# Message gather of the edge superblocks: one superblock fetched row by row on the sync queue, with the round count, the order of the last superblocks and their slots rearranged

A Trainium2 kernel in raw Bass, reviewed for correctness before it was run.

## The reference

~~~python
import numpy as np
import jax
import jax.numpy as jnp
def _softmax(x, axis=-1):
    return jax.nn.softmax(x, axis=axis)
def _gelu(x):
    return jax.nn.gelu(x, approximate=True)
def _silu(x):
    return jax.nn.silu(x)
def _sigmoid(x):
    return jax.nn.sigmoid(x)
def _layernorm(x, axis=-1, eps=1e-05):
    m = jnp.mean(x, axis=axis, keepdims=True)
    v = jnp.var(x, axis=axis, keepdims=True)
    return (x - m) / jnp.sqrt(v + eps)
def _scatter_add(tgt, idx, src, axis=0):
    return tgt.at[idx].add(src)
def _segment_sum(src, seg, n):
    return jax.ops.segment_sum(src, seg, n)
kernel_name = 'mk_gnn_preln_d1_gnn_r8_4a04e2'
def setup_inputs(seed: int=0):
    np.random.seed(seed)
    _w = jnp.asarray
    def _rec_inputs():
        import jax
        import jax.numpy as jnp
        _gk = jax.random.key(seed)
        x = -0.0003713 + 1 * jax.random.normal(jax.random.fold_in(_gk, 1), (12500, 128), jnp.float32)
        src = jax.random.randint(jax.random.fold_in(_gk, 2), (200000,), 0, 12500, jnp.int32)
        dst = jnp.minimum((12500 * jax.random.uniform(jax.random.fold_in(_gk, 3), (200000,)) ** 2.0).astype(jnp.int32), 99999)
        _o = jnp.argsort(dst, stable=True)
        src = src[_o]
        dst = dst[_o]
        edge_type_4 = jax.random.randint(jax.random.fold_in(_gk, 12), (200000,), 0, 4, jnp.int32)
        return (x, src, dst, edge_type_4)
    x, src, dst, edge_type_4 = _rec_inputs()
    def _L0_gnn_setup():
        import jax, jax.numpy as jnp
        import numpy as np
        N_NODES = 12500
        N_EDGES = 75000
        IN_FEATS = 128
        OUT_FEATS = 128
        N_ETYPES = 4
        key = jax.random.key(seed)
        k_x, k_ei, k_et, k_w, k_b = jax.random.split(key, 5)
        x = jax.random.normal(k_x, (N_NODES, IN_FEATS), dtype=jnp.float32)
        edge_index = jax.random.randint(k_ei, (2, N_EDGES), 0, N_NODES, dtype=jnp.int64)
        edge_types = jax.random.randint(k_et, (N_EDGES,), 0, N_ETYPES, dtype=jnp.int64)
        W = jax.random.normal(k_w, (N_ETYPES, IN_FEATS, OUT_FEATS), dtype=jnp.float32) * (1.0 / np.sqrt(IN_FEATS))
        b = jax.random.normal(k_b, (N_ETYPES, OUT_FEATS), dtype=jnp.float32) * 0.01
        return {'x': x, 'edge_index': edge_index, 'edge_types': edge_types, 'W': W, 'b': b}
    _L0_gnn_all = _L0_gnn_setup()
    _L0_gnn_in = {k: v for k, v in _L0_gnn_all.items() if k in ('W', 'b')}
    del _L0_gnn_all
    return {'x': x, 'src': src, 'dst': dst, 'edge_type_4': edge_type_4, 'L0_gnn_W': _L0_gnn_in['W'], 'L0_gnn_b': _L0_gnn_in['b']}
def reference(x, src, dst, edge_type_4, L0_gnn_W, L0_gnn_b):
    import jax
    import jax.numpy as jnp
    def _L0_gnn_ref(x, edge_index, edge_types, W, b):
        import jax, jax.numpy as jnp
        import numpy as np
        N_NODES = 12500
        N_EDGES = 75000
        IN_FEATS = 128
        OUT_FEATS = 128
        N_ETYPES = 4
        N = x.shape[0]
        src, dst = (edge_index[0], edge_index[1])
        xs = x[src]
        msgs = jnp.zeros((xs.shape[0], W.shape[2]), dtype=x.dtype)
        for i in range(W.shape[0]):
            mask = (edge_types == i)[:, None]
            msgs = msgs + jnp.where(mask, xs @ W[i] + b[i], 0.0)
        out = jax.ops.segment_sum(msgs, dst, num_segments=N)
        return out
    edge_index = jnp.stack([src, dst])
    h = jnp.maximum(_layernorm(x, axis=-1), 0.0)
    x = x + _L0_gnn_ref(h, edge_index, edge_type_4, L0_gnn_W, L0_gnn_b)
    return x
_drawn_inputs = setup_inputs
def setup_inputs(seed=0):
    import zlib
    import numpy as np
    out = dict(_drawn_inputs(seed))
    spreads = {}
    factors = {'L0_gnn_b': 2.754}
    for name, (base, spread) in spreads.items():
        noise = np.random.default_rng([zlib.crc32(name.encode()), seed]).standard_normal(out[name].shape)
        drawn = base * np.exp(spread * noise) if base else spread * noise
        out[name] = jnp.asarray(drawn.astype(out[name].dtype))
    for name, factor in factors.items():
        out[name] = (out[name] * factor).astype(out[name].dtype)
    return out
~~~

## The kernel before

This version passed the check below.

Parts that the change does not touch are left out, as marked.

~~~python
import concourse.bass as bass
import numpy as np
from concourse import mybir
F32 = mybir.dt.float32
I32 = mybir.dt.int32
ALU = mybir.AluOpType
ACT = mybir.ActivationFunctionType
AX = mybir.AxisListType
P = 128
EPS = 1e-5
SB_TILES = 8
SLOTS = 5
BANKS = 4
LAG = 3
EARLY_SBS = 15
EARLY_ROUNDS = 2
NARROW_ROUNDS = 2
GROUP = 14
STATS_STEPS = 7
LATE_ROUNDS = 2
STORE = 4
Y_SLOTS = 7
EARLY_LEAD = 8
def gnn_program(nc, x, src, dst, etype, w, b, out, table):
    n_nodes, d = x.shape
    n_edges = src.shape[0]
    n_types = w.shape[0]
    ydim = n_types * d
    node_tiles = -(-n_nodes // P)
    full_node_tiles = n_nodes // P
    node_tail = n_nodes - full_node_tiles * P
    edge_tiles = -(-n_edges // P)
    full_edge_tiles = n_edges // P
    edge_tail = n_edges - full_edge_tiles * P
    groups = node_tiles // GROUP
    full_chunks = full_edge_tiles // P
    tail_rows = full_edge_tiles - full_chunks * P
    chunks = 2 * groups
    sb_per_chunk = P // SB_TILES
    full_sbs = edge_tiles // SB_TILES
    last_tiles = edge_tiles - full_sbs * SB_TILES
    rounds = (full_sbs - EARLY_SBS) // SLOTS
    early_tiles = EARLY_SBS * SB_TILES
    pad_dst = node_tiles * P - 1
    type_step = P
    late_sb = full_sbs - LATE_ROUNDS * SLOTS
    stores = -(-node_tiles // STORE)
    assert d == P and n_types * P == 512 and node_tiles % GROUP == 0 and GROUP % Y_SLOTS == 0 and GROUP % 2 == 0
    assert BANKS == LAG + 1 and SLOTS > LAG
    assert rounds * SLOTS + EARLY_SBS == full_sbs and last_tiles and edge_tail and node_tail
    assert full_node_tiles % GROUP == GROUP - 1 and full_chunks < chunks and early_tiles <= P and pad_dst >= n_nodes and node_tiles < type_step
    assert (stores - 1) * STORE < full_node_tiles
    def sb(name, shape, dt=F32):
        return nc.alloc_sbuf_tensor(name, shape, dt)
    def ps(name, shape):
        return nc.alloc_psum_tensor(name, shape, F32)
    def sem(name):
        return nc.alloc_semaphore(name)
    assert EARLY_SBS * EARLY_ROUNDS < rounds - LATE_ROUNDS and d == P
    acc = sb("acc", [P, node_tiles + 1, d])
    table_row = sb("table_row", [P, chunks, P], I32)
    dst_col = sb("dst_col", [P, chunks, P])
    ident = sb("ident", [P, P])
    node_iota = sb("node_iota", [P, P])
    scaled_iota = sb("scaled_iota", [P, P])
    own_tile = sb("own_tile", [P, P])
    next_tile = sb("next_tile", [P, P])
    cut = sb("cut", [1, 2], I32)
    key_iota = sb("key_iota", [P, n_types, P])
    w_sb = sb("w_sb", [d, n_types, d])
    eps = sb("eps", [P, 1])
    lists = sb("lists", [P, 3 * chunks, P], I32)
# ... lines 73 to 80 left out
    sbs = chunks * sb_per_chunk
    assert SLOTS * SB_TILES <= 3 * chunks
    bias = sb("bias", [P, ydim])
    stats = sb("stats", [P, GROUP, 6])
# ... lines 85 to 89 left out
    h_t = sb("h_t", [P, 2, P])
    stage = sb("stage", [P, Y_SLOTS * ydim + 4 * P])
    y = stage[:, 0:Y_SLOTS * ydim].rearrange("p (k f) -> p k f", f=ydim)
    index_f = stage[:, Y_SLOTS * ydim:Y_SLOTS * ydim + 4 * P].rearrange("p (m n) -> p m n", n=P)
    src_col = sb("src_col", [P, early_tiles], I32)
    type_col = sb("type_col", [P, early_tiles])
    key_col = sb("key_col", [P, early_tiles])
    early_x = sb("early_x", [P, early_tiles, d])
    flat_early = early_x[:, :, :].rearrange("p t f -> p (t f)")
    freed = NARROW_ROUNDS * SB_TILES
    e_stats = sb("e_stats", [P, SB_TILES, 6])
    e_mean_var = sb("e_mean_var", [P, SB_TILES, 2])
    e_std = sb("e_std", [P, SB_TILES])
    e_rstd = sb("e_rstd", [P, SB_TILES])
    e_shift = sb("e_shift", [P, SB_TILES])
    y_flat = stage[:, 0:Y_SLOTS * ydim]
    e_h = stage[:, 0:SB_TILES * d].rearrange("p (t f) -> p t f", f=d)
    key_end = SB_TILES * d + 4 * ydim
    key_onehot = stage[:, SB_TILES * d:key_end].rearrange("p (u t f) -> p u t f", u=2, t=2)
    late_keys = flat_early[:, 0:freed * d].rearrange("p (u t f) -> p u t f", u=2, t=2)
    key_homes = [key_onehot[:, 0, :, :], key_onehot[:, 1, :, :], late_keys[:, 0, :, :], late_keys[:, 1, :, :]]
    assert len(key_homes) == SB_TILES // 2 and freed * d == 4 * ydim
    early_onehot = stage[:, key_end:key_end + SB_TILES * P].rearrange("p (t n) -> p t n", n=P)
    assert key_end + SB_TILES * P <= Y_SLOTS * ydim + 4 * P
    type_mask = sb("type_mask", [P, SB_TILES, P])
    h_sums = bias[:, :].rearrange("f (t n) -> f t n", n=P)
    edge_counts = sb("edge_counts", [P, P])
    b_rows = sb("b_rows", [P, d])
    own_messages = sb("messages", [P, SLOTS - 1, SB_TILES, d])
    own_onehot = sb("onehot", [P, SB_TILES, P])
    shared = [lists[:, k * SB_TILES:(k + 1) * SB_TILES, :].bitcast(F32) for k in range(SLOTS)]
    messages = [own_messages[:, k, :, :] for k in range(SLOTS - 1)] + [shared[SLOTS - 1]]
    onehots = [own_onehot[:, :, :]] + shared[0:SLOTS - 1]
    ps_y = ps("ps_y", [P, 2, 512])
    ps_sum = ps("ps_sum", [P, BANKS, 512])
    ps_t = ps_sum[:, BANKS - 2:BANKS, :]
    ps_i = ps("ps_i", [P, 4, P])
    ps_node = ps("ps_node", [P, P])
    ps_mark = ps_y[0:1, 1, ydim - 1:ydim]
    release = ident[:, :].bitcast(mybir.dt.bfloat16)
    ps_key = ps_i[:, :, :].rearrange("p t n -> p (t n)")
    loaded_src0 = sem("loaded_src0")
    loaded_first = sem("loaded_first")
# ... lines 133 to 171 left out
    y_ready = sem("y_ready")
    y_stored = [sem(f"y_stored{k}") for k in range(Y_SLOTS)]
    slot_free = [sem(f"slot_free{k}") for k in range(SLOTS)]
    gathered = [sem(f"gathered{k}") for k in range(SLOTS)]
    early_gathered = sem("early_gathered")
    e_stats_taken = sem("e_stats_taken")
    e_mean_var_ready = sem("e_mean_var_ready")
    e_std_ready = sem("e_std_ready")
    e_rstd_ready = sem("e_rstd_ready")
    e_norm_ready = sem("e_norm_ready")
    e_h_ready = sem("e_h_ready")
    e_mask_ready = sem("e_mask_ready")
    e_used = sem("e_used")
    key_onehot_ready = sem("key_onehot_ready")
    key_onehot_free = sem("key_onehot_free")
    h_sums_ready = sem("h_sums_ready")
    onehot_ready = [sem(f"onehot_ready{half}") for half in range(2)]
    first_half_done = sem("first_half_done")
    pair_done = sem("pair_done")
    pair_added = sem("pair_added")
    stored = sem("stored")
    flat_ranges = ranges[:, :, :].rearrange("p c s -> p (c s)")
    flat_rows = table_row[:, :, :].rearrange("p c t -> p (c t)")
    flat_dst = dst_col[:, :, :].rearrange("p c t -> p (c t)")
    flat_acc = acc[:, :, :].rearrange("p n f -> p (n f)")
    flat_shift = shift[:, :, :].rearrange("p g n -> p (g n)")
    flat_rstd = rstd[:, :, :].rearrange("p g n -> p (g n)")
    w_flat = w_sb[:, :, :].rearrange("i t o -> i (t o)")
    table_rows = table.rearrange("n (t f) -> (n t) f", f=d)
    chunk_edges = P * P
    max_pairs = full_sbs * node_tiles + node_tiles
    def halves(tiles):
        return (0, -(-tiles // 2)), (-(-tiles // 2), tiles)
    def wait(eng, signal, value):
        if not isinstance(value, int) or value > 0:
            eng.wait_ge(signal, value)
    def load_windows(eng, s):
        reg = eng.alloc_register(f"{eng.engine.name}_windows_{nc.next_id()}")
        eng.reg_load([reg], flat_ranges[0:1, bass.ds(s * 4 + 3, 1)])
        return eng.snap(reg, min_val=1, max_val=node_tiles), [reg]
    def counter(eng, name, start=0):
        reg = eng.alloc_register(f"{eng.engine.name}_{name}")
        eng.reg_mov(reg, start)
        return reg, lambda: eng.snap(reg, min_val=start, max_val=max_pairs + start)
    def groups_of(eng, group):
        group(0, False)
        with eng.Fori(1, groups - 1) as g:
            group(g, False)
        group(groups - 1, True)
    with nc.Block() as block:
        @block.sync
        def _(sp):
            lists = ((src_rows, src), (type_rows, etype), (dst_rows, dst))
            def load_chunks(rows, dram, a, z, signal):
                sp.dma_start(rows[:, a:z, :], dram[a * chunk_edges:z * chunk_edges].rearrange("(c r e) -> r c e", r=P, e=P)
                             ).then_inc(signal, 16)
            load_chunks(src_rows, src, 0, 1, loaded_src0)
            load_chunks(src_rows, src, 1, 2, loaded_first)
            for rows, dram in lists[1:]:
                load_chunks(rows, dram, 0, 2, loaded_first)
            sp.wait_ge(pads_set, 3)
            for rows, dram in lists:
                load_chunks(rows, dram, 2, full_chunks, loaded_edges)
                at = full_chunks * chunk_edges
                sp.dma_start(rows[0:tail_rows, full_chunks, :],
                             dram[at:at + tail_rows * P].rearrange("(r e) -> r e", e=P)).then_inc(loaded_edges, 16)
                at += tail_rows * P
                sp.dma_start(rows[tail_rows:tail_rows + 1, full_chunks, 0:edge_tail],
                             dram[at:at + edge_tail].rearrange("(r e) -> r e", r=1)).then_inc(loaded_edges, 16)
            def sp_group(g, tiles):
                if tiles:
                    wait(sp, loaded_x_rest, g * 16)
                    at = (g + 2) * GROUP
                    sp.dma_start(flat_acc[:, bass.ds(at * d, tiles * d)].rearrange("p (n f) -> p n f", f=d),
                                 x[bass.ds(at * P, tiles * P), :].rearrange("(n p) f -> p n f", p=P)).then_inc(loaded_x_rest, 16)
                for i in range(GROUP):
                    n = g * GROUP + i
                    sp.wait_ge(y_ready, n + 3)
                    sp.dma_start(table[bass.ds(n * P, P), :], y[:, i % Y_SLOTS, :]).then_inc(y_stored[i % Y_SLOTS], 16)
            sp_group(0, GROUP)
            with sp.Fori(1, groups - 3) as g:
                sp_group(g, GROUP)
            sp_group(groups - 3, full_node_tiles % GROUP)
            with sp.Fori(groups - 2, groups) as g:
                sp_group(g, 0)
            sp.wait_ge(ranges_made, 1)
            sp.dma_start(ranges[:, :, :], ranges_by_chunk[:, :, :].rearrange("c s k -> c (s k)")).then_inc(ranges_ready, 16)
            with sp.Fori(0, stores - 1) as c:
                sp.wait_ge(settled, c + 2)
                sp.dma_start(out[bass.ds(c * (STORE * P), STORE * P), :].rearrange("(n p) f -> p n f", p=P),
                             flat_acc[:, bass.ds(c * (STORE * d), STORE * d)].rearrange("p (n f) -> p n f", f=d)).then_inc(stored, 16)
            sp.wait_ge(stored, (stores + 1) * 16)
        @block.gpsimd
        def _(pool):
            pool.memset(ident[:, :], 0.0).then_inc(consts, 1)
            pool.wait_ge(consts, 1)
            pool.affine_select(out=ident[:, :], in_=ident[:, :], compare_op=ALU.not_equal, fill=1.0,
                               base=0, pattern=[[-1, P]], channel_multiplier=1).then_inc(consts, 1)
            pool.iota(node_iota[:, :], pattern=[[1, P]], base=0, channel_multiplier=0,
                      allow_small_or_imprecise_dtypes=True).then_inc(consts, 1)
            pool.iota(key_iota[:, :, :], pattern=[[type_step * P, n_types], [1, P]], base=0, channel_multiplier=0,
                      allow_small_or_imprecise_dtypes=True).then_inc(consts, 1)
            pool.memset(own_tile[:, :], 1.0).then_inc(consts, 1)
            pool.wait_ge(consts, 5)
            pool.affine_select(out=own_tile[:, :], in_=own_tile[:, :], compare_op=ALU.is_ge, fill=0.0,
                               base=0, pattern=[[-1, P]], channel_multiplier=1).then_inc(consts, 1)
            pool.wait_ge(early_cols, 1)
            for t in range(early_tiles):
                products = t * node_tiles // early_tiles - EARLY_LEAD
                if products > 0:
                    pool.wait_ge(y_done, products + 2)
                pool.indirect_dma_start(early_x[:, t, :], None, x,
                                        bass.IndirectOffsetOnAxis(ap=src_col[:, t:t + 1], axis=0)).then_inc(early_gathered, 16)
            for k in range(Y_SLOTS):
                pool.wait_ge(y_stored[k], 16 * node_tiles // Y_SLOTS)
            pool.wait_ge(index_cols, groups + 1)
            pool.wait_ge(lohi_ready, 2 * groups)
            def gather(i, k, tiles=SB_TILES):
                wait(pool, slot_free[k], i)
                at = (EARLY_SBS + i * SLOTS + k) * SB_TILES
                for t in range(tiles):
                    rows = edge_tail if at + t == full_edge_tiles else P
                    pool.indirect_dma_start(
                        messages[k][0:rows, t, :], None, table_rows,
                        bass.IndirectOffsetOnAxis(ap=flat_rows[0:rows, at + t:at + t + 1], axis=0)).then_inc(gathered[k], 16)
            for i in range(rounds):
                for k in range(SLOTS):
                    gather(i, k)
            gather(rounds, 0, last_tiles)
        @block.scalar
        def _(act):
            def load_x(a, z, signal):
                act.dma_start(acc[:, a:z, :], x[a * P:z * P, :].rearrange("(n p) f -> p n f", p=P)).then_inc(signal, 16)
            load_x(0, GROUP, loaded_x[0])
            act.dma_start(w_sb[:, :, :], w.rearrange("t i o -> i t o")).then_inc(loaded_w, 16)
            act.dma_start(bias[:, :], b.rearrange("(a t) o -> a (t o)", a=1).broadcast_to([P, ydim])).then_inc(loaded_w, 16)
            load_x(GROUP, 2 * GROUP, loaded_x[1])
            act.wait_ge(dve_consts, 3)
            act.dma_start(acc[0:node_tail, full_node_tiles, :], x[full_node_tiles * P:n_nodes, :]).then_inc(loaded_x_tail, 16)
            act.dma_start(b_rows[0:n_types, :], b).then_inc(loaded_b, 16)
            def make_std(g):
                act.wait_ge(mean_var_ready, (g + 1) * GROUP)
                nc.scalar.activation(std[:, g, :] if isinstance(g, int) else std[:, bass.ds(g, 1), :].rearrange("p a n -> p (a n)"),
                                     mean_var[:, :, 1], ACT.Sqrt,
                                     bias=eps[:, 0:1]).then_inc(std_ready, 1)
            def make_h(n, k):
                act.wait_ge(h_transposed, n)
# ... lines 319 to 329 left out
            def act_group(g, last):
                for i in range(GROUP):
# ... lines 332 to 339 left out
                    nc.scalar.copy(h_t[:, i % 2, :], ps_t[:, i % 2, 0:P]).then_inc(h_t_ready, 1)
                    if i == STATS_STEPS + 2 and not last:
                        make_std(g + 1)
                index_columns(g)
            groups_of(act, act_group)
            act.wait_ge(ranges_ready, 16)
            pair_reg, pair = counter(act, "early_pair")
            with act.Fori(0, EARLY_SBS) as i:
                act.wait_ge(e_mean_var_ready, (i + 1) * SB_TILES)
                nc.scalar.activation(e_std[:, :], e_mean_var[:, :, 1], ACT.Sqrt, bias=eps[:, 0:1]).then_inc(e_std_ready, 1)
                act.wait_ge(e_norm_ready, i + 1)
                act.wait_ge(e_used, i + 1)
                for t in range(SB_TILES):
                    nc.scalar.activation(e_h[:, t, :], flat_early[:, bass.ds((i * SB_TILES + t) * d, d)], ACT.Relu,
# ... lines 354 to 364 left out
            act.wait_ge(windows_summed, 1)
            cut_reg = act.alloc_register("act_settled")
            act.reg_load([cut_reg], cut[0:1, 1:2])
            with act.Fori(0, act.snap(cut_reg, min_val=1, max_val=stores)):
                act.sem_inc(settled, 1)
            act.wait_ge(windows_summed, 2)
            act.sem_inc(settled, stores)
            act.dma_start(out[(stores - 1) * STORE * P:full_node_tiles * P, :].rearrange("(n p) f -> p n f", p=P),
                          acc[:, (stores - 1) * STORE:full_node_tiles, :]).then_inc(stored, 16)
            act.dma_start(out[full_node_tiles * P:n_nodes, :], acc[0:node_tail, full_node_tiles, :]).then_inc(stored, 16)
        @block.vector
        def _(dve):
            nc.vector.memset(eps[:, :], EPS).then_inc(dve_consts, 1)
            nc.vector.memset(acc[:, full_node_tiles:node_tiles + 1, :], 0.0).then_inc(dve_consts, 1)
            nc.vector.memset(b_rows[:, :], 0.0).then_inc(dve_consts, 1)
            nc.vector.memset(type_mask[:, :, :], 0.0).then_inc(mask_cleared, 1)
# ... lines 381 to 385 left out
            dve.wait_ge(early_transposed, 1)
            nc.vector.tensor_copy(src_col[:, :], ps_i[:, 0, 0:early_tiles]).then_inc(early_cols, 1)
            dve.wait_ge(loaded_first, 3 * 16)
            nc.vector.tensor_copy(early_f[:, 1, :], type_rows[:, 0, :]).then_inc(early_f_ready, 1)
# ... lines 390 to 403 left out
            def index_to_f32(g, part):
# ... lines 405 to 411 left out
                elif part == 1:
                    nc.vector.tensor_scalar(index_f[:, 2:4, :], dst_rows[:, two, :], 1.0 / P, None, ALU.mult).then_inc(index_f_ready, 1)
                else:
                    nc.vector.tensor_reduce(lohi[:, part - 2, two], dst_rows[:, two, :], AX.X,
# ... lines 416 to 424 left out
            def dve_group(g, last):
# ... lines 426 to 431 left out
                for i in range(GROUP):
# ... lines 433 to 440 left out
                    if joined:
                        dve.wait_ge(stats_taken, (g + 1) * GROUP + joined[-1] + 1)
                    wait(dve, y_stored[i % Y_SLOTS], (g * (GROUP // Y_SLOTS) + i // Y_SLOTS) * 16)
                    dve.wait_ge(y_done, n + 3)
                    nc.vector.tensor_tensor(y[:, i % Y_SLOTS, :], ps_y[:, i % 2, :], bias[:, :], ALU.add).then_inc(y_ready, 1)
                    for m in joined:
                        join_stats(m)
# ... lines 448 to 465 left out
            nc.vector.tensor_scalar_add(ranges_by_chunk[:, :, 3], ranges_by_chunk[:, :, 0], 1.0).then_inc(ranges_made, 1)
            nc.vector.memset(ps_sum[:, :, 0:d], 0.0).then_inc(pair_added, 1)
            dve.wait_ge(early_transposed, 2)
            nc.vector.tensor_copy(type_col[:, :], ps_i[:, 0, 0:early_tiles]).then_inc(own_steps, 1)
            dve.wait_ge(own_steps, 8)
            dve.wait_ge(index_cols, groups + 1)
            dve.wait_ge(consts, 6)
            nc.vector.scalar_tensor_tensor(out=key_col[:, :], in0=type_col[:, :], scalar=float(type_step),
                                           in1=dst_col[:, 0, 0:early_tiles], op0=ALU.mult, op1=ALU.add).then_inc(own_steps, 1)
            nc.vector.tensor_scalar(scaled_iota[:, :], node_iota[:, :], 1.0 / P, None, ALU.mult).then_inc(masks, 1)
            nc.vector.tensor_scalar(key_iota[:, :, :], key_iota[:, :, :], 1.0 / P, None, ALU.mult).then_inc(masks, 1)
            nc.vector.tensor_scalar(next_tile[:, :], own_tile[:, :], -1.0, 1.0, ALU.mult, ALU.add).then_inc(masks, 1)
            dve.wait_ge(own_steps, 9)
            dve.wait_ge(ranges_ready, 16)
            for k in range(Y_SLOTS):
                dve.wait_ge(y_stored[k], 16 * node_tiles // Y_SLOTS)
            nc.vector.tensor_reduce(cut[:, 0:1], flat_ranges.rearrange("p (s k) -> p s k", k=4)[:, late_sb - LAG:, 2], AX.X, ALU.min
                                    ).then_inc(cut_steps, 1)
            dve.wait_ge(cut_steps, 1)
            nc.vector.tensor_scalar(cut[:, 0:1], cut[:, 0:1], STORE.bit_length() - 1, None, ALU.arith_shift_right).then_inc(cut_steps, 1)
            dve.wait_ge(cut_steps, 2)
            nc.vector.tensor_scalar_add(cut[:, 1:2], cut[:, 0:1], 1.0).then_inc(cut_ready, 1)
            dve.wait_ge(early_gathered, 16 * early_tiles)
            dve.sem_inc(key_onehot_free, 4)
            dve.wait_ge(h_ready, node_tiles)
            dve.wait_ge(mask_cleared, 1)
            dve.wait_ge(masks, 3)
# ... lines 493 to 501 left out
            def add_sums(low, bank, signal):
# ... lines 503 to 507 left out
                for n, mine in enumerate((own_tile, next_tile)):
                    rows = flat_acc[:, bass.ds(at + n * d, d)]
                    ins = nc.vector.scalar_tensor_tensor(out=rows, in0=sums, scalar=mine[:, bass.ds(place, 1)], in1=rows,
                                                         op0=ALU.mult, op1=ALU.add)
                ins.then_inc(signal, 1)
            def pairs_needed():
                return dve.snap(needed_reg, min_val=1, max_val=max_pairs + LAG)
            def make_onehot(s, home, tiles, tile, needed):
                for half, (a, z) in enumerate(halves(tiles)):
                    dve.wait_ge(pair_done if half else first_half_done, needed)
                    nc.vector.scalar_tensor_tensor(
                        out=home[:, a:z, :],
# ... lines 520 to 523 left out
            def next_pair(q):
# ... lines 525 to 530 left out
                dve.reg_add(pair_reg, pair_reg, 1)
            def superblock(s, home, tiles, keys=0):
                windows_reg = dve.alloc_register(f"dve_windows_{nc.next_id()}")
                dve.reg_load([place_reg, tile_reg, windows_reg], flat_ranges[0:1, bass.ds(s * 4 + 1, 3)])
# ... lines 535 to 539 left out
                with dve.Fori(0, windows):
# ... lines 541 to 545 left out
                    if keys:
                        nc.vector.scalar_tensor_tensor(out=ps_i[:, :, :], in0=node_iota[:, :].unsqueeze(1).broadcast_to([P, n_types, P]),
                                                       scalar=node_iota[:, bass.ds(place, 1)], in1=key_iota[:, :, :],
                                                       op0=ALU.is_lt, op1=ALU.add).then_inc(key_places_made, 1)
                    dve.wait_ge(places_made, q)
                    make_onehot(s, home, tiles, tile, needed)
                    if keys:
                        p = early_count()
                        dve.wait_ge(key_places_made, p + 1)
                        for u in range(tiles // 2):
                            dve.wait_ge(key_onehot_free, p * (tiles // 2) + (u + 5 - keys))
                            nc.vector.scalar_tensor_tensor(
                                out=key_homes[u % keys],
# ... lines 559 to 570 left out
            def finish_windows():
                last = pair()
                for n in range(LAG):
                    dve.wait_ge(pair_done, last + n)
                    dve.wait_ge(pair_added, last)
                    wait(dve, last_window_added, n)
                    add_sums(low_regs[LAG - 1 - n], bass.ds((last + (1 + n)) % BANKS, 1), last_window_added)
                dve.wait_ge(last_window_added, LAG)
                dve.sem_inc(windows_summed, 1)
            def early_rows(i):
                for t in range(SB_TILES):
                    nc.vector.bn_stats(e_stats[:, t, :], flat_early[:, bass.ds((i * SB_TILES + t) * d, d)]).then_inc(e_stats_taken, 1)
                dve.wait_ge(e_stats_taken, (i + 1) * SB_TILES)
                dve.wait_ge(e_used, i + 1)
                nc.vector.tensor_tensor(
                    type_mask[:, :, 0:n_types], node_iota[:, 0:n_types].unsqueeze(1).broadcast_to([P, SB_TILES, n_types]),
                    type_col[:, bass.ds(i * SB_TILES, SB_TILES)].unsqueeze(2).broadcast_to([P, SB_TILES, n_types]),
                    ALU.is_equal).then_inc(e_mask_ready, 1)
                for t in range(SB_TILES):
# ... lines 590 to 596 left out
            def early_round(i, keys):
                s = EARLY_SBS + i * (EARLY_ROUNDS * SLOTS)
                for m in range(EARLY_ROUNDS * SLOTS):
                    superblock(s + m, onehots[m % SLOTS], SB_TILES)
                    if m == LAG:
                        early_rows(i)
                    elif m == 2 * LAG:
                        early_norm(i)
                superblock(i, early_onehot, SB_TILES, keys)
            with dve.Fori(0, NARROW_ROUNDS) as i:
                early_round(i, 2)
            with dve.Fori(NARROW_ROUNDS, EARLY_SBS) as i:
                early_round(i, SB_TILES // 2)
            def table_rounds(a, z):
                with dve.Fori(a, z) as i:
                    for k in range(SLOTS):
                        superblock(EARLY_SBS + i * SLOTS + k, onehots[k], SB_TILES)
            table_rounds(EARLY_SBS * EARLY_ROUNDS, rounds - LATE_ROUNDS)
            settled_windows()
            table_rounds(rounds - LATE_ROUNDS, rounds)
            superblock(full_sbs, onehots[0], last_tiles)
            finish_windows()
        @block.tensor
        def _(pe):
            pe.wait_ge(consts, 2)
            pe.wait_ge(early_f_ready, 1)
            nc.tensor.transpose(ps_i[:, 0, :], early_f[:, 0, :], ident[:, :]).then_inc(early_transposed, 1)
            def transpose_h(n, k):
                pe.wait_ge(h_ready, n + 1)
                nc.tensor.transpose(ps_t[:, k, 0:P], h[:, k, :], ident[:, :]).then_inc(h_transposed, 1)
            def pe_group(g, last):
                for i in range(GROUP):
                    n = g * GROUP + i
                    if not (last and i == GROUP - 1):
                        transpose_h(n + 1, (i + 1) % 2)
                    pe.wait_ge(h_t_ready, n + 1)
                    pe.wait_ge(y_ready, n + 1)
                    nc.tensor.matmul(ps_y[:, i % 2, :], h_t[:, i % 2, :], w_flat, start=True, stop=True).then_inc(y_done, 1)
                    if i == GROUP - 2:
                        pe.wait_ge(index_f_ready, (g + 1) * 2)
                        pe.wait_ge(index_cols, g + 1)
                        for m in range(4):
                            nc.tensor.transpose(ps_i[:, m, :], index_f[:, m, :], ident[:, :]).then_inc(index_transposed, 1)
            pe.sem_inc(h_transposed, 1)
            pe.sem_inc(y_done, 2)
# ... lines 642 to 645 left out
            groups_of(pe, pe_group)
            pe.wait_ge(h_t_ready, node_tiles)
            pe.wait_ge(lohi_ready, 2 * groups)
            for m in range(2):
                nc.tensor.transpose(ps_t[0:chunks, m, 0:P], lohi[:, m, :], ident[:, :]).then_inc(lohi_transposed, 1)
            pe.wait_ge(early_f_ready, 2)
            pe.wait_ge(index_cols, groups + 1)
            nc.tensor.transpose(ps_i[:, 0, :], early_f[:, 1, :], ident[:, :]).then_inc(early_transposed, 1)
            pe.wait_ge(loaded_b, 16)
            pe.wait_ge(ranges_ready, 16)
            pe.wait_ge(y_ready, node_tiles + 2)
            pe.sem_inc(first_half_done, LAG)
            pe.sem_inc(pair_done, LAG)
            pe.sem_inc(e_used, 1)
            pair_reg, pair = counter(pe, "pair", 1)
            first_reg = pe.alloc_register("pe_first_pair")
            p_reg, early_count = counter(pe, "early_pair")
            def pairs_done_since(signal):
                pe.wait_ge(pair_done, pe.snap(first_reg, min_val=1, max_val=max_pairs + 1) + (LAG - 1))
                pe.sem_inc(signal, 1)
            def superblock(s, k, tiles, needed, frees, at_once=False):
                windows, regs = load_windows(pe, s)
                pe.reg_mov(first_reg, pair_reg)
                with pe.Fori(0, windows):
                    q = pair()
                    pe.wait_ge(gathered[k], needed)
                    pe.wait_ge(pair_added, q)
                    for half, (a, z) in enumerate(halves(tiles)):
                        pe.wait_ge(onehot_ready[half], q)
                        for t in range(a, z):
                            ins = nc.tensor.matmul(ps_sum[:, bass.ds(q % BANKS, 1), 0:d], onehots[k][:, t, :], messages[k][:, t, :],
                                                   start=(t == 0), stop=(t == tiles - 1))
                        ins.then_inc(pair_done if half else first_half_done, 1)
                    pe.reg_add(pair_reg, pair_reg, 1)
                if frees is not None:
                    pairs_done_since(slot_free[frees])
                if at_once:
                    nc.tensor.matmul(ps_mark, release[:, 0:1], release[:, 0:1], start=True, stop=True).then_inc(slot_free[k], 1)
                for r in regs:
                    pe.free_register(r)
            def early_superblock(i, keys):
                windows, regs = load_windows(pe, i)
                with pe.Fori(0, windows):
                    q, p = pair(), early_count()
                    pe.wait_ge(e_mask_ready, i + 1)
                    for half, (a, z) in enumerate(halves(SB_TILES)):
                        pe.wait_ge(onehot_ready[half], q)
                        for t in range(a, z):
                            ins = nc.tensor.matmul(ps_y[:, 1, 0:P], type_mask[:, t, :], early_onehot[:, t, :],
                                                   start=(t == 0), stop=(t == SB_TILES - 1))
                        if half == 0:
                            ins.then_inc(first_half_done, 1)
                    pe.wait_ge(e_h_ready, (i + 1) * SB_TILES)
                    for u in range(SB_TILES // 2):
                        pe.wait_ge(key_onehot_ready, p * (SB_TILES // 2) + (u + 1))
                        for t in range(2):
                            ins = nc.tensor.matmul(ps_y[:, 0, :], e_h[:, 2 * u + t, :], key_homes[u % keys][:, t, :],
                                                   start=(u == 0 and t == 0), stop=(u == SB_TILES // 2 - 1 and t == 1))
                        ins.then_inc(key_onehot_free, 1)
                    pe.wait_ge(pair_added, q)
                    pe.wait_ge(h_sums_ready, p + 1)
                    for t in range(n_types):
                        nc.tensor.matmul(ps_sum[:, bass.ds(q % BANKS, 1), 0:d], h_sums[:, t, :], w_sb[:, t, :],
                                         start=(t == 0), stop=False)
                    nc.tensor.matmul(ps_sum[:, bass.ds(q % BANKS, 1), 0:d], edge_counts[:, :], b_rows[:, :],
                                     start=False, stop=True).then_inc(pair_done, 1)
                    pe.reg_add(pair_reg, pair_reg, 1)
                    pe.reg_add(p_reg, p_reg, 1)
                pe.sem_inc(e_used, 1)
                for r in regs:
                    pe.free_register(r)
            def table_round(i, first_frees, early_next=False):
                for k in range(SLOTS):
                    superblock(EARLY_SBS + i * SLOTS + k, k, SB_TILES, (i + 1) * (16 * SB_TILES), k - 1 if k else first_frees, early_next and k == SLOTS - 1)
            for a, z, keys in ((0, NARROW_ROUNDS, 2), (NARROW_ROUNDS, EARLY_SBS, SB_TILES // 2)):
                with pe.Fori(a, z) as i:
                    for m in range(EARLY_ROUNDS):
                        table_round(i * EARLY_ROUNDS + m, SLOTS - 1 if m else None, m == EARLY_ROUNDS - 1)
                    early_superblock(i, keys)
            table_round(EARLY_SBS * EARLY_ROUNDS, None)
            with pe.Fori(EARLY_SBS * EARLY_ROUNDS + 1, rounds) as i:
                table_round(i, SLOTS - 1)
            superblock(full_sbs, 0, last_tiles, rounds * 16 * SB_TILES + 16 * last_tiles, None)
_INS = ["x", "src", "dst", "edge_type_4", "L0_gnn_W", "L0_gnn_b"]
def kernel(**inputs):
    import concourse.bacc as _bacc
    from concourse.bass_utils import run_bass_kernel_spmd as _run
    nc = _bacc.Bacc("TRN2", target_bir_lowering=False, num_devices=1)
    arrays, args = {}, []
    for name in _INS:
        a = np.ascontiguousarray(inputs[name])
        arrays[f"in_{name}"] = a
        args.append(nc.dram_tensor(f"in_{name}", a.shape, mybir.dt.from_np(a.dtype), kind="ExternalInput").ap())
    n_nodes, d = inputs["x"].shape
    n_types = inputs["L0_gnn_W"].shape[0]
    args.append(nc.dram_tensor("out", (n_nodes, d), F32, kind="ExternalOutput").ap())
    rows = -(-n_nodes // P) * P
    args.append(nc.dram_tensor("message_table", (rows, n_types * d), F32).ap())
    gnn_program(nc, *args)
    r = _run(nc, [arrays], core_ids=[0])
    return r.results[0]["out"]
~~~

## The change

The indirect gathers on the gpsimd queue pace the table phase, so one superblock of 1024 edges is moved off that queue. The sync engine, idle after the table has been stored, loads that superblock's row numbers into registers and issues one plain DMA per row into a part of `early_x` that the early superblocks no longer need. The remaining superblocks keep the five-slot rotation for 35 rounds. The fetched superblock, four leftover superblocks and the three-tile tail then finish the sum.

~~~diff
--- before.py
+++ after.py
@@ -16,9 +16,10 @@
 EARLY_ROUNDS = 2
 NARROW_ROUNDS = 2
 GROUP = 14
 STATS_STEPS = 7
-LATE_ROUNDS = 2
+LATE_ROUNDS = 1
+FETCHED_SBS = 1
 STORE = 4
 Y_SLOTS = 7
 EARLY_LEAD = 8
 def gnn_program(nc, x, src, dst, etype, w, b, out, table):
@@ -38,17 +39,19 @@
     chunks = 2 * groups
     sb_per_chunk = P // SB_TILES
     full_sbs = edge_tiles // SB_TILES
     last_tiles = edge_tiles - full_sbs * SB_TILES
-    rounds = (full_sbs - EARLY_SBS) // SLOTS
+    rounds = (full_sbs - EARLY_SBS - FETCHED_SBS) // SLOTS
+    rest_sbs = full_sbs - EARLY_SBS - FETCHED_SBS - rounds * SLOTS
+    late_sb = EARLY_SBS + (rounds - LATE_ROUNDS) * SLOTS
+    fetched_sb = full_sbs - FETCHED_SBS
     early_tiles = EARLY_SBS * SB_TILES
     pad_dst = node_tiles * P - 1
     type_step = P
-    late_sb = full_sbs - LATE_ROUNDS * SLOTS
     stores = -(-node_tiles // STORE)
     assert d == P and n_types * P == 512 and node_tiles % GROUP == 0 and GROUP % Y_SLOTS == 0 and GROUP % 2 == 0
     assert BANKS == LAG + 1 and SLOTS > LAG
-    assert rounds * SLOTS + EARLY_SBS == full_sbs and last_tiles and edge_tail and node_tail
+    assert rest_sbs and (NARROW_ROUNDS + FETCHED_SBS) * SB_TILES < early_tiles and last_tiles and edge_tail and node_tail
     assert full_node_tiles % GROUP == GROUP - 1 and full_chunks < chunks and early_tiles <= P and pad_dst >= n_nodes and node_tiles < type_step
     assert (stores - 1) * STORE < full_node_tiles
     def sb(name, shape, dt=F32):
         return nc.alloc_sbuf_tensor(name, shape, dt)
@@ -110,8 +113,9 @@
     key_homes = [key_onehot[:, 0, :, :], key_onehot[:, 1, :, :], late_keys[:, 0, :, :], late_keys[:, 1, :, :]]
     assert len(key_homes) == SB_TILES // 2 and freed * d == 4 * ydim
     early_onehot = stage[:, key_end:key_end + SB_TILES * P].rearrange("p (t n) -> p t n", n=P)
     assert key_end + SB_TILES * P <= Y_SLOTS * ydim + 4 * P
+    row_tiles = [early_x[:, freed + j * SB_TILES:freed + (j + 1) * SB_TILES, :] for j in range(FETCHED_SBS)]
     type_mask = sb("type_mask", [P, SB_TILES, P])
     h_sums = bias[:, :].rearrange("f (t n) -> f t n", n=P)
     edge_counts = sb("edge_counts", [P, P])
     b_rows = sb("b_rows", [P, d])
@@ -189,8 +193,9 @@
     first_half_done = sem("first_half_done")
     pair_done = sem("pair_done")
     pair_added = sem("pair_added")
     stored = sem("stored")
+    rows_landed = [sem(f"rows_landed{j}") for j in range(FETCHED_SBS)]
     flat_ranges = ranges[:, :, :].rearrange("p c s -> p (c s)")
     flat_rows = table_row[:, :, :].rearrange("p c t -> p (c t)")
     flat_dst = dst_col[:, :, :].rearrange("p c t -> p (c t)")
     flat_acc = acc[:, :, :].rearrange("p n f -> p (n f)")
@@ -255,8 +260,19 @@
             with sp.Fori(groups - 2, groups) as g:
                 sp_group(g, 0)
             sp.wait_ge(ranges_made, 1)
             sp.dma_start(ranges[:, :, :], ranges_by_chunk[:, :, :].rearrange("c s k -> c (s k)")).then_inc(ranges_ready, 16)
+            for k in range(Y_SLOTS):
+                sp.wait_ge(y_stored[k], 16 * node_tiles // Y_SLOTS)
+            row_regs = [sp.alloc_register(f"row{t}") for t in range(SB_TILES)]
+            for j in range(FETCHED_SBS):
+                sp.wait_ge(e_used, NARROW_ROUNDS + j + 2)
+                at = (fetched_sb + j) * SB_TILES
+                for e in range(P):
+                    sp.reg_load(row_regs, flat_rows[e:e + 1, at:at + SB_TILES])
+                    for t in range(SB_TILES):
+                        row = sp.snap(row_regs[t], min_val=0, max_val=node_tiles * P * n_types - 1)
+                        sp.dma_start(row_tiles[j][e:e + 1, t, :], table_rows[bass.ds(row, 1), :]).then_inc(rows_landed[j], 16)
             with sp.Fori(0, stores - 1) as c:
                 sp.wait_ge(settled, c + 2)
                 sp.dma_start(out[bass.ds(c * (STORE * P), STORE * P), :].rearrange("(n p) f -> p n f", p=P),
                              flat_acc[:, bass.ds(c * (STORE * d), STORE * d)].rearrange("p (n f) -> p n f", f=d)).then_inc(stored, 16)
@@ -287,18 +303,20 @@
             pool.wait_ge(index_cols, groups + 1)
             pool.wait_ge(lohi_ready, 2 * groups)
             def gather(i, k, tiles=SB_TILES):
                 wait(pool, slot_free[k], i)
-                at = (EARLY_SBS + i * SLOTS + k) * SB_TILES
+                at = (EARLY_SBS + i * SLOTS + k) * SB_TILES if tiles == SB_TILES else full_sbs * SB_TILES
                 for t in range(tiles):
                     rows = edge_tail if at + t == full_edge_tiles else P
                     pool.indirect_dma_start(
                         messages[k][0:rows, t, :], None, table_rows,
                         bass.IndirectOffsetOnAxis(ap=flat_rows[0:rows, at + t:at + t + 1], axis=0)).then_inc(gathered[k], 16)
             for i in range(rounds):
                 for k in range(SLOTS):
                     gather(i, k)
-            gather(rounds, 0, last_tiles)
+            for k in range(rest_sbs):
+                gather(rounds, k)
+            gather(rounds, rest_sbs, last_tiles)
         @block.scalar
         def _(act):
             def load_x(a, z, signal):
                 act.dma_start(acc[:, a:z, :], x[a * P:z * P, :].rearrange("(n p) f -> p n f", p=P)).then_inc(signal, 16)
@@ -613,9 +631,13 @@
                         superblock(EARLY_SBS + i * SLOTS + k, onehots[k], SB_TILES)
             table_rounds(EARLY_SBS * EARLY_ROUNDS, rounds - LATE_ROUNDS)
             settled_windows()
             table_rounds(rounds - LATE_ROUNDS, rounds)
-            superblock(full_sbs, onehots[0], last_tiles)
+            for j in range(FETCHED_SBS):
+                superblock(fetched_sb + j, onehots[j % SLOTS], SB_TILES)
+            for k in range(rest_sbs):
+                superblock(EARLY_SBS + rounds * SLOTS + k, onehots[(FETCHED_SBS + k) % SLOTS], SB_TILES)
+            superblock(full_sbs, onehots[(FETCHED_SBS + rest_sbs) % SLOTS], last_tiles)
             finish_windows()
         @block.tensor
         def _(pe):
             pe.wait_ge(consts, 2)
@@ -662,19 +684,21 @@
             p_reg, early_count = counter(pe, "early_pair")
             def pairs_done_since(signal):
                 pe.wait_ge(pair_done, pe.snap(first_reg, min_val=1, max_val=max_pairs + 1) + (LAG - 1))
                 pe.sem_inc(signal, 1)
-            def superblock(s, k, tiles, needed, frees, at_once=False):
+            def superblock(s, k, tiles, needed, frees, at_once=False, home=None, landed=None):
+                rows, landed = (messages[k], gathered[k]) if landed is None else (row_tiles[k], landed)
+                home = onehots[k if home is None else home]
                 windows, regs = load_windows(pe, s)
                 pe.reg_mov(first_reg, pair_reg)
                 with pe.Fori(0, windows):
                     q = pair()
-                    pe.wait_ge(gathered[k], needed)
+                    pe.wait_ge(landed, needed)
                     pe.wait_ge(pair_added, q)
                     for half, (a, z) in enumerate(halves(tiles)):
                         pe.wait_ge(onehot_ready[half], q)
                         for t in range(a, z):
-                            ins = nc.tensor.matmul(ps_sum[:, bass.ds(q % BANKS, 1), 0:d], onehots[k][:, t, :], messages[k][:, t, :],
+                            ins = nc.tensor.matmul(ps_sum[:, bass.ds(q % BANKS, 1), 0:d], home[:, t, :], rows[:, t, :],
                                                    start=(t == 0), stop=(t == tiles - 1))
                         ins.then_inc(pair_done if half else first_half_done, 1)
                     pe.reg_add(pair_reg, pair_reg, 1)
                 if frees is not None:
@@ -724,9 +748,13 @@
                     early_superblock(i, keys)
             table_round(EARLY_SBS * EARLY_ROUNDS, None)
             with pe.Fori(EARLY_SBS * EARLY_ROUNDS + 1, rounds) as i:
                 table_round(i, SLOTS - 1)
-            superblock(full_sbs, 0, last_tiles, rounds * 16 * SB_TILES + 16 * last_tiles, None)
+            for j in range(FETCHED_SBS):
+                superblock(fetched_sb + j, j, SB_TILES, 16 * SB_TILES * P, None, home=j % SLOTS, landed=rows_landed[j])
+            for k in range(rest_sbs):
+                superblock(EARLY_SBS + rounds * SLOTS + k, k, SB_TILES, (rounds + 1) * (16 * SB_TILES), None, home=(FETCHED_SBS + k) % SLOTS)
+            superblock(full_sbs, rest_sbs, last_tiles, rounds * 16 * SB_TILES + 16 * last_tiles, None, home=(FETCHED_SBS + rest_sbs) % SLOTS)
 _INS = ["x", "src", "dst", "edge_type_4", "L0_gnn_W", "L0_gnn_b"]
 def kernel(**inputs):
     import concourse.bacc as _bacc
     from concourse.bass_utils import run_bass_kernel_spmd as _run
~~~

## The check

The check is the build for the chip, then a run in the instruction-level simulator with its race detector on. The run must end, and the outputs must be finite and agree with the reference within bounds. The ways it can end:

A. it passes
B. a data race: two accesses to the same memory (SBUF, PSUM or DRAM) that nothing orders, a PSUM bank conflict among them
C. a semaphore race: a wait that different increments can meet, or an increment or clear that is not ordered with a wait and can change what the wait sees
D. deadlock or hang: instructions wait on each other for ever, whether the build finds the cycle, the simulator stops, or the run times out
E. NaN or inf turns up in an output or on the way
F. wrong values: finite, but they differ from the reference by more than the check allows
G. a read of memory that was never written or still holds another tile's data, or an access out of bounds
H. the build refuses the kernel: no space, an operand or instruction that the hardware rules do not allow, or a check of the builder such as low-precision accumulation
I. the chip stops the program with an error

## The review, before the run

**Sizes.** `edge_tiles` = 1563, `full_sbs` = 195 and `last_tiles` = 3. `rounds` = (195 − 15 − 1) // 5 = 35 and `rest_sbs` = 4. `late_sb` = 185, as before, and `fetched_sb` = 194. The new asserts hold: 24 < 120, and `rest_sbs` is nonzero.

**Destination of the fetch.** `row_tiles[0]` is `early_x` tiles 16..23.
- `late_keys` covers tiles 0..15, so the two do not overlap.
- Tiles 16..23 are read only in early round 2, by DVE `bn_stats` and the ACT Relu.
- `sp.wait_ge(e_used, 4)` is met after `early_superblock(2)`. PE gets there only after `e_h_ready` reaches 24, so both readers are finished.
- The Pool gathers that filled `early_x` are ordered earlier by DVE's wait on `early_gathered`.

**Source of the fetch.**
- SP waits for every `y_stored[k]` at 16·98//7 = 224, so the table is complete.
- `flat_rows` is covered through PE, which waits `index_cols >= groups + 1` before it first increments `e_used`.
- Row numbers reach at most 50175, which matches the `snap` bound. Tiles 1552..1559 hold only real edges.

**`rows_landed`.** There are 1024 DMAs of 16, or 16384, and PE waits for 16·8·128 = 16384. This is the full count, which the Trainium skill's DMA page requires before all data may be taken as landed. The large wait value, the 8-register `reg_load` and the 1024 unrolled DMAs carry a small build risk.

**Order and one-hot homes.** DVE and PE both run round 34, then 194, 190..193, 195. Homes are 0, then 1..4, then 0 on both sides, so the reuse distance stays at five superblocks. `onehots` and `messages` do not alias each other. `cut` takes a minimum over all superblocks from 182 on, so running 194 early does not matter.

**`gathered`.** Slots 0..3 receive 36 gathers, or 4608, matching `(rounds + 1) * 128`. Slot 4 should receive 35·128 + 48, matching the last PE wait, provided its last gather is issued.

**`slot_free`, the least trusted place.** `gather(i, k)` waits `slot_free[k] >= i`.
- Slots 0..3 are freed by the superblock of slot k+1 in the same round. That gives 35 increments over rounds 0..34, so `gather(35, 0..3)` proceeds.
- Slot 4 is freed either by `at_once` or by the next round's k = 0 through `first_frees`.
  - Early loop, 15 trips: `table_round(2i, None)` gives none. `table_round(2i+1, SLOTS - 1, True)` gives one at k = 0 and one through `at_once`. The total is 30.
  - `table_round(EARLY_SBS * EARLY_ROUNDS, None)` gives none.
  - `pe.Fori(31, 35)` gives four, for rounds 30..33. The total is 34.
  - The fetched superblock, all four rest superblocks and the last one pass `frees` as `None`, with `at_once` False. They add nothing.

Slot 4's release after round 34 is therefore never signalled. The old code did not need it, because its tail used slot 0 in `gather(rounds, 0, last_tiles)`. The new tail is `gather(rounds, rest_sbs, last_tiles)` = `gather(35, 4, 3)`, which waits `slot_free[4] >= 35` against a final value of 34.

Pool stops there. PE finishes 194 and 190..193, then waits in the last superblock for `gathered[4] >= 4528`, which stays at 4480. DVE then waits for PE in the tail or in `finish_windows`. `windows_summed` never reaches 2, so ACT cannot release the remaining `settled` counts and SP never completes `stored`. No shown line adds to `slot_free[4]` elsewhere. Initial credits would make the zero-skipping `wait(pool, slot_free[k], i)` too permissive, so the omitted lines are unlikely to hold any.

One superblock freeing slot 4 after round 34, for example `frees=SLOTS - 1` on the fetched one, would close the gap. A `rest_sbs` below 4 would avoid it.

**Numerics.** Only the summation order shifts, in fp32.

Chances: A 4%, B 2%, C 1%, D 88%, E 0.5%, F 1%, G 0.5%, H 2.5%, I 0.5%.

Forecast: D

## The result

The version deadlocked.

~~~text
DeadlockException: Deadlock detected!
simulate(): machine quiescent with 5 timeline(s) still parked — deadlock:
  core 0 I-12739: parked on SemWait { wait: SyncWait { sync_type: semaphore, id: 154, ant_name: Some("slot_free4"), wait_mode: sem_ge_imm, wait_value: Some(35), wait_reg: None }, receive_overhead_ns: 8 }
  core 0 I-13346: parked on SemWait { wait: SyncWait { sync_type: semaphore, id: 132, ant_name: Some("windows_summed"), wait_mode: sem_ge_imm, wait_value: Some(2), wait_reg: None }, receive_overhead_ns: 4 }
  core 0 I-17828: parked on SemWait { wait: SyncWait { sync_type: semaphore, id: 175, ant_name: Some("pair_done"), wait_mode: sem_ge_reg, wait_value: None, wait_reg: Some("DVE_tmp_17803") }, receive_overhead_ns: 11 }
  core 0 I-20115: parked on SemWait { wait: SyncWait { sync_type: semaphore, id: 159, ant_name: Some("gathered4"), wait_mode: sem_ge_imm, wait_value: Some(4528), wait_reg: None }, receive_overhead_ns: 12 }
  core 0 I-21204: parked on SemWait { wait: SyncWait { sync_type: semaphore, id: 128, ant_name: Some("settled"), wait_mode: sem_ge_reg, wait_value: None, wait_reg: Some("SP_tmp_7760") }, receive_overhead_ns: 0 }
  The program has branches, so an instruction said to be still to come may never run.
  Core 0: PL is stuck at I-12739 (RegisterMove, just before kernel.py:310): slot_free4 (Sem154) is 34 and must be >= 35. Everything found on this core that adds to it has run; PE I-19703 (EventSemaphore, just before kernel.py:215) is the last in program order.
  Core 0: DVE is stuck at I-17828 (EventSemaphore, just after kernel.py:528): pair_done (Sem175) is 202 and must be >= 203. PE I-20127 (Matmult, kernel.py:700) would add 1, but comes 4 instructions after I-20115, where PE is stuck.
  Core 0: PE is stuck at I-20115 (EventSemaphore, just before kernel.py:700): gathered4 (Sem159) is 4480 and must be >= 4528. PL I-12740 (DMACopy, kernel.py:310) would add 16, but comes 1 instruction after I-12739, where PL is stuck; 2 more instructions would add to it.
  Core 0: ACT is stuck at I-13346 (EventSemaphore, just before kernel.py:390): windows_summed (Sem132) is 1 and must be >= 2. DVE I-17864 (EventSemaphore, just after kernel.py:528) would add 1, but comes 7 instructions after I-17828, where DVE is stuck.
  Core 0: SP is stuck at I-21204 (FusedRegOps, just before kernel.py:277): settled (Sem128) is 22 and must be >= 23. ACT I-13346 (EventSemaphore, just before kernel.py:390) would add 25, but ACT is stuck at it.
~~~

## The repair

A later version passed the same check. Against the failing version:

~~~diff
--- before.py
+++ after.py
@@ -744,19 +744,19 @@
             for a, z, keys in ((0, NARROW_ROUNDS, 2), (NARROW_ROUNDS, EARLY_SBS, SB_TILES // 2)):
                 with pe.Fori(a, z) as i:
                     for m in range(EARLY_ROUNDS):
                         table_round(i * EARLY_ROUNDS + m, SLOTS - 1 if m else None, m == EARLY_ROUNDS - 1)
                     early_superblock(i, keys)
             table_round(EARLY_SBS * EARLY_ROUNDS, None)
             with pe.Fori(EARLY_SBS * EARLY_ROUNDS + 1, rounds) as i:
                 table_round(i, SLOTS - 1)
             for j in range(FETCHED_SBS):
-                superblock(fetched_sb + j, j, SB_TILES, 16 * SB_TILES * P, None, home=j % SLOTS, landed=rows_landed[j])
+                superblock(fetched_sb + j, j, SB_TILES, 16 * SB_TILES * P, None if j else SLOTS - 1, home=j % SLOTS, landed=rows_landed[j])
             for k in range(rest_sbs):
                 superblock(EARLY_SBS + rounds * SLOTS + k, k, SB_TILES, (rounds + 1) * (16 * SB_TILES), None, home=(FETCHED_SBS + k) % SLOTS)
             superblock(full_sbs, rest_sbs, last_tiles, rounds * 16 * SB_TILES + 16 * last_tiles, None, home=(FETCHED_SBS + rest_sbs) % SLOTS)
 _INS = ["x", "src", "dst", "edge_type_4", "L0_gnn_W", "L0_gnn_b"]
 def kernel(**inputs):
     import concourse.bacc as _bacc
     from concourse.bass_utils import run_bass_kernel_spmd as _run
     nc = _bacc.Bacc("TRN2", target_bir_lowering=False, num_devices=1)
     arrays, args = {}, []
~~~

## Why

**The fault.** The tail's gather moved from slot 0 to slot 4, but no PE line frees slot 4 after the last full round.

The constants give `rounds` = (195 − 15 − 1) // 5 = 35 and `rest_sbs` = 4. The last Pool call, `gather(rounds, rest_sbs, last_tiles)`, is therefore `gather(35, 4, 3)`. Its first step, `wait(pool, slot_free[k], i)`, needs `slot_free4` to reach 35.

PE runs the full rounds, which alone add to that semaphore, in three parts of the code.
- In the early loop of 15 trips, the second `table_round` frees slot 4 once through `first_frees` at k = 0 and once through `at_once`. That makes 30.
- `table_round(EARLY_SBS * EARLY_ROUNDS, None)` is round 30 and frees nothing in slot 4.
- `pe.Fori(EARLY_SBS * EARLY_ROUNDS + 1, rounds)` runs rounds 31 to 34, and each frees slot 4 for the round before. That makes 4.

The total is 34, which covers rounds 0 to 33. Round 34's use of slot 4 would be released by the next superblock, but the fetched, rest and last superblocks all pass `frees` as `None`. Slots 0 to 3 are released by the next slot within the same round, so they reach 35 and their leftover gathers run.

The old kernel had 36 rounds. Slot 4's last gather there needed 35 and got 30 + 5. The tail waited on slot 0 for 36, which it received. A missing last release of slot 4 did no harm.

**The chain.** On Pool, the wait is in the last gather call. On PE, the order is round 34, the fetched superblock, four rest superblocks, then the last superblock.
- PE has passed everything before the last superblock, and nothing it has left frees slot 4. The tool says of `slot_free4` that it "is 34 and must be >= 35. Everything found on this core that adds to it has run".
- Pool therefore never issues the three tail gathers. `gathered4` stays at 35 · 128 = 4480, and PE's last superblock waits for 4528.
- DVE waits for `pair_done` 203, which the last superblock's matmul would supply.
- ACT waits for `windows_summed` 2, which DVE would supply at its end.
- SP waits for `settled` 23, which ACT's `act.sem_inc(settled, stores)` would supply with 25.

The root is a release that no line produces. Pool waits for it directly, and the other four engines are held up behind Pool.

**The repair.** The only changed line passes `None if j else SLOTS - 1` to the fetched superblock. For j = 0, `pairs_done_since(slot_free[4])` now runs after that superblock and brings the count to 35.

This is a cure. `pair_done` starts at `LAG` and the pair counter at 1. The wait for `first_reg + (LAG - 1)` therefore means that every pair before the fetched superblock is done, including those that read `messages[4]` in round 34. Pool may then overwrite the slot. PE reaches the release without needing the tail's gather, so no new cycle arises. The `if j` part has no effect while `FETCHED_SBS` is 1; it keeps the release single if there are more.

**Not settled.** The failing run stopped before any output comparison. The tool also does not say in which shown statement DVE is parked; the place fits `finish_windows`, since the `windows_summed` increment comes 7 instructions later.

## On a chip

The fault would hang a chip too, because the increment is missing from the kernel's own instruction stream: Pool would wait for a 35th `slot_free4` count that no instruction supplies. The Trainium skill's page on debugging hangs lists unsatisfiable semaphore waits among the causes of kernel hangs, and describes a run that outlives its time limit as ending in `NRT_TIMEOUT` or status 1204. No chip run is shown.

## The review in hindsight

The review was right, and the deciding step was counting `slot_free` per slot instead of for the rotation as a whole. It noted that slots 0 to 3 are freed inside the same round while slot 4 depends on the next round's k = 0. It then summed 30 + 0 + 4 = 34 against the wait for 35.

It also compared with the old tail, which used slot 0, and so explained why the missing release had been harmless. Its figures 34, 35, 4480 and 4528 are those in the tool's text, and the fix it suggested, `frees=SLOTS - 1` on the fetched superblock, is what the repair does.

The omitted lines could have held an extra increment. The review judged that unlikely, since an initial credit would let earlier gathers run too soon, and the tool found no further increment. It left open whether DVE would stop "in the tail or in `finish_windows`", which did not affect the forecast.

## What to carry to other kernels

When the tail of a slot rotation changes length or moves to another slot, count releases against the last wait for each slot separately. A release that is issued by the next use in the rotation is missing after the final round unless the tail issues it. A shortfall that was harmless because nobody reused that slot becomes a deadlock as soon as one more gather has to wait for that release. Check every `None` passed for a release argument in the code after the loops.
